# A change to a kernel

A Trainium2 kernel in raw Bass. Each change is traced through the code before it is run; then its result is given, and at the end why.

## The inputs

From the reference program:

~~~python
kernel_name = 'mk_xattn_ffn_d1_seqx_r4_293de5'
~~~

The reference program's inputs, by name, type and shape:

~~~text
x: float32 [2, 512, 512]
ctx_2048: float32 [2, 1024, 512]
L0_xattn_Wq: float32 [512, 512]
L0_xattn_bq: float32 [512]
L0_xattn_Wkv: float32 [512, 1024]
L0_xattn_bkv: float32 [1024]
L0_xattn_Wp: float32 [512, 512]
L0_xattn_bp: float32 [512]
L0_ffn_Wg: float32 [8, 512, 512]
L0_ffn_Wu: float32 [8, 512, 512]
L0_ffn_Wd: float32 [8, 512, 512]
L0_ffn_Wr: float32 [512, 8]
L0_ffn_temperature: float32 [1]
~~~

## The kernel

This version passes the check below. Parts that the changes do not touch are left out, as marked.

~~~python
import concourse.bass as bass
from concourse import mybir
from contextlib import ExitStack
import numpy as np
F32, F16, BF16 = mybir.dt.float32, mybir.dt.float16, mybir.dt.bfloat16
I16, I32 = mybir.dt.int16, mybir.dt.int32
ALU = mybir.AluOpType
ACT = mybir.ActivationFunctionType
AX = mybir.AxisListType
P = 128
T, S, D = 1024, 2048, 512
H, HD = 16, 32
HQ = 8
E, F = 8, 512
HALF = T // 2
DK = D // P
QT, KT = T // P, S // P
SG = S // 512
WS = 64.0
PS = 2.0 ** 14
SUBNORMAL = 2.0 ** 24
Q_BANKS = (4, 5, 7, 3)
LN255 = float(np.log(255.0))
HALVES = (slice(0, 2), slice(2, 4))
PASSES = ((0, 0), (0, 1), (1, 0))
LN_EPS = 1e-5
RSQRT_GUESS = 0x5F3759DF
GOLDEN_CENTER = float(1.0 / np.e)
GOLDEN_LOWER = float(0.5 - np.log(4.0 / 3.0))
GOLDEN_UPPER = 0.5
class Steps:
    def __init__(self, engine, sem, base=0, passed=None):
        self.engine, self.sem, self.base, self.n, self.passed = engine, sem, base, 0, passed
    def mark(self, instruction):
        self.n += 1
        instruction.then_inc(self.sem, 1)
        return self.n
    def after(self, n):
        self.engine.wait_ge(self.sem, self.base + n)
    def link(self, instruction):
        self.mark(instruction)
        self.engine.wait_ge(self.sem, self.base + self.n)
        if self.passed:
            self.passed()
def before(k, n):
    return max(k - n, 0) if isinstance(k, int) else k - n
def xattn_moe(nc, A_x, A_ctx, A_wq, A_bq, A_wkv, A_bkv, A_wp, A_bp, A_wg, A_wu, A_wd, A_wr, A_temp, out):
    x_t = A_x.rearrange("b (t p) d -> p (b t) d", p=P)
# ... lines 49 to 51 left out
    x1_rows = nc.dram_tensor("x1_rows", (T, 2 * D), F16, kind="Internal").ap()
    w_rows = [w.rearrange("e (c p) n -> e p c n", p=P) for w in (A_wg, A_wu, A_wd)]
    ctx = ExitStack()
    with ctx:
        def sb(name, shape, dt=F32):
            return ctx.enter_context(nc.sbuf_tensor(name, shape, dt))
        def sem(name):
            return ctx.enter_context(nc.semaphore(name))
# ... lines 60 to 62 left out
        spare = sb("spare", [P, 12288])
        work = sb("work", [P, 13824])
        resid = sb("resid", [P, QT, D])
        values_region = sb("values_region", [P, KT * D // 2])
        def view(region, at, words, dt, pattern=None, **dims):
            v = region[:, at:at + words]
            if dt != F32:
                v = v.bitcast(dt)
            return v.rearrange(pattern, **dims) if pattern else v
        key_parts = view(keys_region, 0, H * S // 4, F16, "p (h k) -> p h k", h=H // 2)
        q_int = view(query_region, 0, H * T // 4, F16, "p (h q) -> p h q", h=H // 2)
        v_int = view(values_region, 0, KT * D // 2, F16, "p (t d) -> p t d", t=KT)
        tok_T = view(token_region, 0, DK * T, F16, "p (k t) -> p k t", k=2 * DK)
        wkv_raw = view(token_region, 0, DK * 2 * D, F32, "p (c n) -> p c n", c=DK)
        wkv_hl = view(query_region, 0, DK * 2 * D, F16, "p (l c n) -> p l c n", l=2, c=DK)
        v_T = view(spare, 0, DK * S, F32, "p (m k) -> p m k", m=DK)
        wq_hl = view(spare, 8192, 2048, F16, "p (l c n) -> p l c n", l=2, c=DK)
        wp_raw = view(spare, 10240, 2048, F32, "p (c n) -> p c n", c=DK)
        ctx_T = view(work, 0, 8192, F16, "p (g s k t) -> p g s k t", g=SG, s=DK, k=2 * DK)
        ctx_raw = view(work, 8192, 2048, F32, "p (s d) -> p s d", s=DK)
        wq_raw = view(work, 8192, 2048, F32, "p (c n) -> p c n", c=DK)
        ctx_hl = view(work, 10240, 2048, F16, "p (s l d) -> p s l d", s=DK, l=2)
        bias_raw = view(work, 12288, 1024, F32, "p (n d) -> p n d", n=2)
        bias_hi = view(work, 13312, 512, F16, "p (n d) -> p n d", n=2)
        k_cut = [view(values_region, 512 * n, 512, F16, "p (h r d) -> p h r d", h=H, r=2) for n in range(2)]
        k_deq = [view(values_region, 1024 + 512 * n, 512, F32, "p (h d) -> p h d", h=H) for n in range(2)]
        k_int = [view(values_region, 2048 + 256 * n, 256, I16, "p (h d) -> p h d", h=H) for n in range(2)]
        x_norm = view(values_region, 2560, 512, F32)
        x_hl = view(values_region, 3072, 512, F16, "p (l d) -> p l d", l=2)
        bp_all = view(values_region, 3584, 512, F32)
        q_cut = [view(work, 12288 + 512 * n, 512, F16, "p (h r d) -> p h r d", h=H, r=2) for n in range(2)]
        q_i16 = [view(work, 13312 + 256 * n, 256, I16, "p (h d) -> p h d", h=H) for n in range(2)]
        v_i16 = view(work, 0, DK * S // 2, I16, "p (m k) -> p m k", m=DK)
        v_T_int = view(work, 4096, DK * S // 2, F16, "p (m k) -> p m k", m=DK)
        p_int = [view(work, 1024 * n, 1024, I16) for n in range(4)]
        p_bits = [view(work, 1024 * n, 1024, F16) for n in range(4)]
        staged = [view(spare, 6144 + 2048 * n, 2048, F32) for n in range(2)]
        p_T = [view(work, 4096 + 1024 * n, 1024, F16, "p (t q) -> p t q", t=KT) for n in range(4)]
        att = view(work, 8192, 512, F32)
        att_hl = view(work, 8704, 512, F16, "p (l d) -> p l d", l=2)
        att_T = view(work, 9216, 512, F16, "p (k t) -> p k t", k=2 * DK)
        q_now = view(work, 9728, 512, F16, "p (h q) -> p h q", h=H // 2)
        wp_hl = view(work, 10240, 2048, F16, "p (l c n) -> p l c n", l=2, c=DK)
        x1 = view(work, 12288, 512, F32)
        x1_norm = view(work, 12800, 512, F32)
        x1_hl = view(work, 13312, 512, F16, "p (l d) -> p l d", l=2)
        g_gt, g_eq = (view(work, 10240 + 512 * n, 512, F32, "p (t a b) -> p t a b", t=QT, a=E) for n in range(2))
        tok_w = view(work, 11264, QT * E * 5 // 2, BF16, "p (t e c) -> p t e c", t=QT, e=E)
        slot = view(work, 11424, QT * E, F32, "p (t e) -> p t e", t=QT)
        masks = view(work, 11488, (QT + 1) * E // 2, BF16)
        mask = masks[:, 0:QT * E].rearrange("p (t e) -> p t e", t=QT)
        w_raw = [view(spare, 2048 * m, 2048, F32, "p (c n) -> p c n", c=DK) for m in range(3)]
        w_hl = [[view(region, at + 2048 * m, 2048, F16, "p (l c n) -> p l c n", l=2, c=DK) for m in range(3)]
                for region, at in ((spare, 6144), (keys_region, 0))]
        y_out = view(keys_region, 6144, 2048, F32, "p (s d) -> p s d", s=DK)
        hid_T = [view(query_region, 2048 * c, 2048, F16, "p (l f t) -> p l f t", l=2, f=DK) for c in range(2)]
        x_sel_T = [view(work, 2048 * c, 2048, F16, "p (s k t) -> p s k t", s=DK, k=2 * DK) for c in range(2)]
        x_sel = [view(work, 4096 + 2048 * c, 2048, F16, "p (s n) -> p s n", s=DK) for c in range(2)]
        select = view(work, 8192, 2048, BF16, "p (t s) -> p t s", t=QT)
        e_work = resid[:, :, :].rearrange("p t d -> p (t d)")
        tanh_g = [view(e_work, 512 * n, 512, F32) for n in range(2)]
        gate_1 = [view(e_work, 1024 + 512 * n, 512, F32) for n in range(2)]
        hidden = [view(e_work, 2048 + 512 * n, 512, F32) for n in range(2)]
        scratch = sb("scratch", [P, P])
        bias_hl = sb("bias_hl", [P, 2, D], F16)
        bias_one = sb("bias_one", [P, P], F16)
        bv_col = sb("bv_col", [P, DK])
        wr_raw = sb("wr_raw", [P, DK, E])
        wr_hl = sb("wr_hl", [P, 2, DK, E], F16)
        temp = sb("temp", [P, 1])
        r_temp = sb("r_temp", [P, 1])
# ... lines 134 to 146 left out
        s_low = sb("s_low", [P, 2, 2])
        exp_bias = sb("exp_bias", [P, 2])
        p_sum = sb("p_sum", [P, H])
        p_rsum = sb("p_rsum", [P, HQ])
# ... lines 151 to 157 left out
        g_count = sb("g_count", [P, E])
        n_max = sb("n_max", [P, 1], I32)
        ones = sb("ones", [P, P], BF16)
        earlier = sb("earlier", [P, P], BF16)
        slot_row = sb("slot_row", [P, HALF], F16)
        token = sb("token", [P, 3, QT], I32)
        slot_now = sb("slot_now", [P, QT])
        slot_tok_f = sb("slot_tok_f", [P, DK])
        slot_tok = [sb(f"slot_tok{c}", [P, DK], I32) for c in range(2)]
        slot_w = [sb(f"slot_w{c}", [P, DK]) for c in range(2)]
        psum = ctx.enter_context(nc.psum_tensor("psum", [P, 8, 512], F32))
        def bank(b):
            return psum[:, b, :]
# ... lines 171 to 174 left out
        dve_passed, pe_passed, act_passed = sem("dve_passed"), sem("pe_passed"), sem("act_passed")
        const_ready = sem("const_ready")
        wkv_hi, wkv_ready, ctx_hi, ctx_cut = (sem(n) for n in ("wkv_hi", "wkv_ready", "ctx_hi", "ctx_cut"))
        ctxT_in = [sem(f"ctxT_in{t}") for t in range(DK)]
        bias_in, bias_cut, bias_ready = sem("bias_in"), sem("bias_cut"), sem("bias_ready")
        k_full, k_deq_ready, k_hi = sem("k_full"), sem("k_deq_ready"), sem("k_hi")
        k_out, k_cut_ready, kT_in = ([sem(f"{n}{b}") for b in range(2)] for n in ("k_out", "k_cut_ready", "kT_in"))
        v_full, v_max_done, v_scaled, v_rounded, v_halved, vT_in = (
            sem(n) for n in ("v_full", "v_max_done", "v_scaled", "v_rounded", "v_halved", "vT_in"))
        v_out = [sem(f"v_out{b}") for b in range(2)]
        ln_summed, ln_ready, x_norm_ready, x_hi, x_cut, xT_in, x_biased = (
            sem(n) for n in ("ln_summed", "ln_ready", "x_norm_ready", "x_hi", "x_cut", "xT_in", "x_biased"))
        wq_hi, wq_ready, wp_hi, wp_ready = (
            sem(n) for n in ("wq_hi", "wq_ready", "wp_hi", "wp_ready"))
        q_full = sem("q_full")
        q_out, q_cut_ready, qT_in = ([sem(f"{n}{b}") for b in range(2)] for n in ("q_out", "q_cut_ready", "qT_in"))
        scores_full, scores_taken, bias_made, exp_done = (
            sem(n) for n in ("scores_full", "scores_taken", "bias_made", "exp_done"))
        pv_done = sem("pv_done")
        probsT_in = [sem(f"probsT_in{b}") for b in range(4)]
        att_ready, att_cut, attT_in = (sem(n) for n in ("att_ready", "att_cut", "attT_in"))
        proj_full, proj_out, x1_added, x1T_in = (sem(n) for n in ("proj_full", "proj_out", "x1_added", "x1T_in"))
        att_hi, x1_normed, x1_hi, x1_cut = sem("att_hi"), sem("x1_normed"), sem("x1_hi"), sem("x1_cut")
        q_now_ready, x1_stats, pool_passed = (sem(n) for n in ("q_now_ready", "x1_stats", "pool_passed"))
        deviation_ready = sem("deviation_ready")
        logits_full = sem("logits_full")
        neg_exp, dist_ready, dist_exp = sem("neg_exp"), sem("dist_ready"), sem("dist_exp")
        tri_ready = sem("tri_ready")
        mask_ready, count_full, n_ready = sem("mask_ready"), sem("count_full"), sem("n_ready")
        w_in = [sem(f"w_in{m}") for m in range(3)]
        w_hi = [sem(f"w_hi{m}") for m in range(3)]
        w_ready = [sem(f"w_ready{m}") for m in range(3)]
        select_ready, list_full, slots_ready = sem("select_ready"), sem("list_full"), sem("slots_ready")
        gathered = [[sem(f"gathered{c}{t}") for t in range(DK)] for c in range(2)]
        selT_in = [sem(f"selT_in{c}") for c in range(2)]
        gate_full, up_full, tanh_ready = sem("gate_full"), sem("up_full"), sem("tanh_ready")
        hidden_ready = [sem(f"hidden_ready{b}") for b in range(2)]
# ... lines 212 to 218 left out
        def _(sp):
            def passed():
                sp.sem_inc(sp_passed, 1)
            def load_ctx(g):
                sp.dma_start(ctx_raw, ctx_g[bass.ds(g, 1)].rearrange("a p s d -> (a p) s d")).then_inc(ctx_in, 16)
            load_ctx(0)
            with nc.allow_non_contiguous_dma("small constants"):
                for row in (0, 32):
                    sp.dma_start(bias_raw[row:row + 1, 0, :], A_bkv[0:D].unsqueeze(0)).then_inc(bias_in, 16)
                    sp.dma_start(bias_raw[row:row + 1, 1, :], A_bq.unsqueeze(0)).then_inc(bias_in, 16)
                sp.dma_start(wkv_raw[:, :, 0:D], wkv_v[:, :, 0:D]).then_inc(wkv_in[0], 16)
                sp.dma_start(bv_col[:, :], A_bkv[D:2 * D].rearrange("(m p) -> p m", p=P)).then_inc(small_in, 16)
                sp.dma_start(wkv_raw[:, :, D:2 * D], wkv_v[:, :, D:2 * D]).then_inc(wkv_in[1], 16)
            def transpose_ctx(g):
                for t in range(DK):
                    if t in (0, DK // 2):
                        sp.wait_ge(ctx_cut, 2 * g + t // 2 + 1)
                        passed()
                    sp.dma_start_transpose(ctx_T[:, bass.ds(g, 1), t].rearrange("p a k t -> p (a k) t"),
                                           ctx_hl[:, t].rearrange("p l d -> p (l d)")).then_inc(ctxT_in[t], 16)
            def transpose_keys(i, b):
                sp.wait_ge(k_cut_ready[b], i + 1)
                passed()
                sp.dma_start_transpose(key_parts[:, :, bass.ds(i * 2 * P + b * P, P)], k_cut[b].rearrange("p h r d -> p (h r d)")
                                       ).then_inc(kT_in[b], 16)
            def transpose_x(j):
                sp.wait_ge(x_cut, j + 1)
                passed()
                sp.dma_start_transpose(tok_T[:, :, bass.ds(j * P, P)], x_hl.rearrange("p l d -> p (l d)")).then_inc(xT_in, 16)
            def key_pair(i):
                transpose_keys(i, 0)
                transpose_keys(i, 1)
                transpose_x(i)
# ... lines 252 to 272 left out
            for b in range(2):
                sp.wait_ge(kT_in[b], 16 * KT // 2)
            sp.wait_ge(xT_in, 16 * QT)
            sp.wait_ge(x_biased, QT)
            with sp.Fori(0, QT // 2) as i:
                for b in range(2):
                    sp.wait_ge(q_cut_ready[b], i + 1)
                    passed()
                    sp.dma_start_transpose(q_int[:, :, bass.ds(i * 2 * P + b * P, P)], q_cut[b].rearrange("p h r d -> p (h r d)")
                                           ).then_inc(qT_in[b], 16)
                sp.wait_ge(v_halved, i + 1)
                passed()
                sp.dma_start_transpose(v_int[:, :, bass.ds(i * P, P)], v_T_int[:, bass.ds(i, 1), :].rearrange("p a k -> p (a k)")
                                       ).then_inc(vT_in, 16)
            sp.wait_ge(vT_in, 16 * DK)
            def load_weights(k, e, matrices=range(3)):
                for m in matrices:
                    sp.wait_ge(w_ready[m], k)
                    passed()
                    src = w_rows[m][bass.ds(e, 1)].rearrange("a p c n -> (a p) c n")
                    sp.dma_start(w_raw[m], src).then_inc(w_in[m], 16)
            def transpose_attention(j):
                sp.wait_ge(att_cut, j + 1)
                passed()
                sp.dma_start_transpose(att_T, att_hl.rearrange("p l d -> p (l d)")).then_inc(attT_in, 16)
            def store_rows(j):
                sp.wait_ge(x1_cut, j + 1)
                passed()
                rows = x1_hl.rearrange("p l d -> p (l d)")
                sp.dma_start_transpose(tok_T[:, :, bass.ds(j * P, P)], rows).then_inc(x1T_in, 16)
                sp.dma_start(x1_rows[bass.ds(j * P, P), :], rows).then_inc(rows_stored, 16)
                sp.dma_start(out_rows[bass.ds(j * P, P), :], x1).then_inc(stored, 16)
            def transpose_tile(i, first, after_rows):
                for h in range(H):
                    u = H * i + h
                    sp.wait_ge(exp_done, u + 1)
                    passed()
                    if not first or h >= 4:
                        sp.wait_ge(pv_done, u - 3)
                        passed()
                    sp.dma_start_transpose(p_T[h % 4], p_bits[h % 4]).then_inc(probsT_in[h % 4], 16)
                    if first and h in (9, 11, 13):
                        sp.wait_ge(v_rounded, DK)
                        load_weights(0, 0, [(h - 9) // 2])
                    if h == 2 and after_rows:
                        store_rows(i - 2)
                    if h == 3 and not first:
                        transpose_attention(i - 1)
            transpose_tile(0, True, False)
            transpose_tile(1, False, False)
            with sp.Fori(2, QT) as i:
                transpose_tile(i, False, True)
            store_rows(QT - 2)
            transpose_attention(QT - 1)
            store_rows(QT - 1)
            def transpose_selected(i, par):
                for t in range(DK):
                    sp.wait_ge(gathered[par][t], 16 * i + 16)
                    if t == 0:
                        sp.wait_ge(up_full, DK * before(2 * i + par, 1))
                    passed()
                    sp.dma_start_transpose(x_sel_T[par][:, t], x_sel[par][:, t, :]).then_inc(selT_in[par], 16)
            def experts(k0):
                i0 = k0 // 2
                if k0:
                    load_weights(k0, 0)
                load_weights(k0 + 1, 1)
                transpose_selected(i0, 0)
                with sp.Fori(0, E // 2 - 1) as i:
                    transpose_selected(i + i0, 1)
                    load_weights(2 * i + 2 + k0, 2 * i + 2)
                    transpose_selected(i + 1 + i0, 0)
                    load_weights(2 * i + 3 + k0, 2 * i + 3)
                transpose_selected(E // 2 - 1 + i0, 1)
# ... lines 347 to 353 left out
        def _(pool):
            def passed():
                pool.sem_inc(pool_passed, 1)
            own = Steps(pool, pool_step)
# ... lines 358 to 377 left out
            def rsqrt_steps(own, var, y, t):
                own.link(nc.gpsimd.tensor_scalar(var, var, LN_EPS, None, ALU.add))
                own.link(nc.gpsimd.tensor_scalar(y.bitcast(I32), var.bitcast(I32), -0.5, float(RSQRT_GUESS), ALU.mult, ALU.add))
                for _ in range(3):
                    own.link(nc.gpsimd.tensor_tensor(t, y, y, ALU.mult))
                    own.link(nc.gpsimd.tensor_tensor(t, t, var, ALU.mult))
                    own.link(nc.gpsimd.tensor_scalar(t, t, -0.5, 1.5, ALU.mult, ALU.add))
                    own.link(nc.gpsimd.tensor_tensor(y, y, t, ALU.mult))
            def row(j):
                return resid[:, bass.ds(j, 1), :].rearrange("p a d -> p (a d)")
            def keys_low(j):
                for b in range(2):
                    pool.wait_ge(k_hi, 2 * j + b + 1)
                    nc.gpsimd.tensor_tensor(k_cut[b][:, :, 1, :], k_deq[b], k_cut[b][:, :, 0, :], ALU.subtract
                                            ).then_inc(k_cut_ready[b], 1)
            def x_low(j):
                pool.wait_ge(x_hi, j + 1)
                nc.gpsimd.tensor_tensor(x_hl[:, 1, :], x_norm, x_hl[:, 0, :], ALU.subtract).then_inc(x_cut, 1)
                nc.gpsimd.tensor_tensor(row(j), row(j), bp_all, ALU.add).then_inc(x_biased, 1)
            keys_low(0)
            pool.wait_ge(ln_summed, 1)
            own.mark(nc.gpsimd.tensor_copy(ln_mean[:, :], ln_mv[:, :, 0]))
            own.link(nc.gpsimd.tensor_copy(ln_a[:, :], ln_mv[:, :, 1]))
            rsqrt_steps(own, ln_a[:, :], ln_rstd[:, :], ln_b[:, :])
            pool.sem_inc(ln_ready, 1)
            pool.wait_ge(small_in, 64)
            x_low(0)
            with pool.Fori(1, QT) as j:
                keys_low(j)
                x_low(j)
            def queries_now(i, second):
                pairs = slice(DK * second, DK * second + DK)
                nc.gpsimd.tensor_copy(q_now[:, pairs, :], q_int[:, pairs, bass.ds(i * P, P)]).then_inc(q_now_ready, 1)
            norm_steps = 15
            def attention_lo(j):
                pool.wait_ge(att_hi, j + 1)
                nc.gpsimd.tensor_tensor(att_hl[:, 1, :], att, att_hl[:, 0, :], ALU.subtract).then_inc(att_cut, 1)
            def add_rows(j):
                for half in range(2):
                    columns = slice(256 * half, 256 * half + 256)
                    pool.wait_ge(proj_out, 2 * j + half + 1)
                    passed()
                    nc.gpsimd.tensor_tensor(x1[:, columns], x1[:, columns], row(j)[:, columns], ALU.add).then_inc(x1_added, 1)
            def deviation(j):
                add_rows(j)
                pool.wait_ge(x1_stats, j + 1)
                passed()
                own = Steps(pool, pool_step, norm_base + norm_steps * j, passed)
                own.link(nc.gpsimd.tensor_copy(ln1_var[:, :], ln1_mv[:, 1:2]))
                rsqrt_steps(own, ln1_var[:, :], ln1_y[:, :], ln1_t[:, :])
                assert own.n == norm_steps
            def normalise(j):
                deviation(j)
                nc.gpsimd.tensor_scalar(x1_norm, x1, ln1_mv[:, 0:1], ln1_y[:, :], ALU.subtract, ALU.mult).then_inc(x1_normed, 1)
                pool.wait_ge(x1_hi, j + 1)
                nc.gpsimd.tensor_tensor(x1_hl[:, 1, :], x1_norm, x1_hl[:, 0, :], ALU.subtract).then_inc(x1_cut, 1)
            def next_queries(i, second):
                pool.wait_ge(scores_full, 2 * H * (i - 1) + H * (1 + second))
                passed()
                queries_now(i, second)
            pool.wait_ge(wq_ready, 1)
            pool.wait_ge(qT_in[0], 16)
            queries_now(0, 0)
            queries_now(0, 1)
            own.base, own.n = own.base + own.n, 0
            pool.wait_ge(wp_hi, DK)
            for c in range(DK):
                own.link(nc.gpsimd.tensor_scalar(wp_raw[:, c, :], wp_raw[:, c, :], v_fold[:, c:c + 1], None, ALU.mult))
                nc.gpsimd.tensor_tensor(wp_hl[:, 1, c, :], wp_raw[:, c, :], wp_hl[:, 0, c, :], ALU.subtract).then_inc(wp_ready, 1)
            for b in range(2):
                pool.wait_ge(qT_in[b], 16 * QT // 2)
            next_queries(1, 0)
            norm_base = own.base + own.n
            with pool.Fori(0, QT - 2) as j:
                next_queries(j + 1, 1)
                attention_lo(j)
                next_queries(j + 2, 0)
                normalise(j)
            next_queries(QT - 1, 1)
            attention_lo(QT - 2)
            deviation(QT - 2)
            pool.sem_inc(deviation_ready, 1)
            def gather(i, par):
                k = 2 * i + par
                pool.wait_ge(slots_ready, k + 1)
                pool.wait_ge(selT_in[par], 64 * i)
                passed()
                for t in range(DK):
                    nc.gpsimd.indirect_dma_start(
                        x_sel[par][:, t, :], None, x1_rows, bass.IndirectOffsetOnAxis(ap=slot_tok[par][:, t:t + 1], axis=0)
                    ).then_inc(gathered[par][t], 16)
            def scatter(i, par):
                k = 2 * i + par
                for t in range(DK):
                    pool.wait_ge(y_ready[t % 2], 2 * k + t // 2 + 1)
                    if t == 0:
                        for other in y_added:
                            pool.wait_ge(other, 16 * k)
                    passed()
                    nc.gpsimd.indirect_dma_start(
                        out_rows, bass.IndirectOffsetOnAxis(ap=slot_tok[par][:, t:t + 1], axis=0), y_out[:, t, :], None,
                        compute_op=ALU.add).then_inc(y_added[t], 16)
            def experts(k0):
                i0 = k0 // 2
# ... lines 482 to 500 left out
        def _(act):
            def ctx_high(g):
                act.wait_ge(ctx_in, 16 * g + 16)
                for t in range(DK):
                    act.wait_ge(ctxT_in[t], 16 * g)
                act.sem_inc(act_passed, 1)
                for half in HALVES:
                    nc.scalar.activation(ctx_hl[:, half, 0, :], ctx_raw[:, half, :], ACT.Copy).then_inc(ctx_hi, 1)
            def wkv_high(n):
                act.wait_ge(wkv_in[n], 16)
                part = slice(n * D, (n + 1) * D)
                for half in HALVES:
                    nc.scalar.activation(wkv_hl[:, 0, half, part], wkv_raw[:, half, part], ACT.Copy, scale=WS).then_inc(wkv_hi, 1)
            ctx_high(0)
            act.wait_ge(const_ready, 3)
            act.wait_ge(bias_in, 64)
            nc.scalar.activation(bias_hl[0:1, :, :], bias_raw[0:1, :, :], ACT.Copy, scale=WS).then_inc(bias_cut, 1)
            wkv_high(0)
            nc.scalar.activation(bias_hi[32:33, :, :], bias_raw[32:33, :, :], ACT.Copy, scale=WS).then_inc(bias_cut, 1)
            wkv_high(1)
            act.wait_ge(small_in, 64)
            def key_group(g, following):
                for t in range(DK):
# ... lines 524 to 528 left out
                    nc.scalar.activation(v_T[:, t, bass.ds(g * 512, 512)], bank(2 + b), ACT.Identity,
                                         bias=bv_col[:, t:t + 1], scale=1.0 / WS).then_inc(v_out[b], 1)
                    if b:
                        j = 2 * g + t // 2
# ... lines 533 to 537 left out
            with act.Fori(0, SG - 1) as g:
                key_group(g, True)
            act.wait_ge(wq_in, 16)
            nc.scalar.activation(wq_hl[:, 0], wq_raw, ACT.Copy, scale=WS).then_inc(wq_hi, 1)
            key_group(SG - 1, False)
            act.wait_ge(v_scaled, 2)
            act.wait_ge(wp_in, 16)
            with act.Fori(0, QT // 2) as i:
                nc.scalar.activation(v_i16[:, bass.ds(i, 1), :].rearrange("p a k -> p (a k)"),
                                     v_T[:, bass.ds(i, 1), :].rearrange("p a k -> p (a k)"), ACT.Copy,
                                     scale=v_rstep[:, bass.ds(i, 1)]).then_inc(v_rounded, 1)
                nc.scalar.activation(wp_hl[:, 0, bass.ds(i, 1), :].rearrange("p a n -> p (a n)"),
                                     wp_raw[:, bass.ds(i, 1), :].rearrange("p a n -> p (a n)"), ACT.Copy,
                                     scale=v_fold[:, bass.ds(i, 1)]).then_inc(wp_hi, 1)
                for b in range(2):
                    act.wait_ge(q_out[b], i + 1)
# ... lines 554 to 556 left out
            def cut_weights(k, par, m):
                act.wait_ge(w_in[m], 16 * k + 16)
                nc.scalar.activation(w_hl[par][m][:, 0], w_raw[m], ACT.Copy, scale=WS).then_inc(w_hi[m], 1)
            def cut_attention(j):
                act.wait_ge(att_ready, 2 * j + 2)
                nc.scalar.activation(att_hl[:, 0, :], att, ACT.Copy).then_inc(att_hi, 1)
            def cut_rows(j):
                act.wait_ge(x1_normed, j + 1)
                act.wait_ge(x1T_in, 16 * j)
                act.wait_ge(rows_stored, 16 * j)
                nc.scalar.activation(x1_hl[:, 0, :], x1_norm, ACT.Copy).then_inc(x1_hi, 1)
            def take_projection(j, half):
                if half == 0:
                    act.wait_ge(stored, 16 * j)
                act.wait_ge(proj_full, 2 * j + half + 1)
                nc.scalar.activation(x1[:, 256 * half:256 * half + 256], bank(7)[:, 256:512], ACT.Copy, scale=1.0 / PS).then_inc(proj_out, 1)
            def attention_tile(i, first, after_rows):
                for h in range(H):
                    u = H * i + h
                    act.wait_ge(bias_made, u + 1)
                    if not first or h >= 4:
                        act.wait_ge(probsT_in[h % 4], 64 * i + 16 * (h // 4))
                    nc.scalar.activation(p_int[h % 4], staged[h % 2], ACT.Exp, bias=exp_bias[:, h % 2:h % 2 + 1], scale=-1.0,
                                         accum_out=p_sum[:, h:h + 1]).then_inc(exp_done, 1)
                    if h == 1 and after_rows:
                        cut_rows(i - 2)
                    if h == 3 and not first:
                        cut_attention(i - 1)
                    if h in (8, 12) and not first:
                        take_projection(i - 1, h // 12)
            attention_tile(0, True, False)
            attention_tile(1, False, False)
            with act.Fori(2, QT) as i:
                attention_tile(i, False, True)
            act.wait_ge(exp_done, H * QT)
            cut_weights(0, 0, 0)
            cut_rows(QT - 2)
            cut_attention(QT - 1)
            cut_weights(0, 0, 1)
            act.wait_ge(wp_ready, DK)
            cut_weights(0, 0, 2)
            cut_rows(QT - 1)
            act.wait_ge(logits_full, 1)
            nc.scalar.activation(g_inh[:, :, :], bank(2)[:, 0:QT * E].rearrange("p (t e) -> p t e", t=QT), ACT.Exp,
                                 scale=r_temp[:, 0:1]).then_inc(neg_exp, 1)
            act.wait_ge(dist_ready, 1)
            nc.scalar.activation(g_fb[:, :, :], g_dist[:, :, :], ACT.Exp, scale=-1.0 / 0.3).then_inc(dist_exp, 1)
            nc.scalar.activation(g_w[:, :, :], g_dist[:, :, :], ACT.Exp, scale=-1.0 / 0.1).then_inc(dist_exp, 1)
            def expert(i, par, following):
                k = 2 * i + par
                def hidden_hi(f):
                    act.wait_ge(hidden_ready[f % 2], 2 * k + f // 2 + 1)
                    nc.scalar.activation(hid_T[par][:, 0, f, :], hidden[f % 2], ACT.Copy).then_inc(hid_hi, 1)
                for f in range(DK):
# ... lines 611 to 613 left out
                    act.wait_ge(hidden_ready[f % 2], 2 * k + f // 2)
                    nc.scalar.activation(tanh_g[f % 2], bank(f % 2), ACT.Tanh, scale=0.5 / WS).then_inc(tanh_ready, 1)
                    if following and f in (1, 2):
                        cut_weights(k + 1, 1 - par, f - 1)
# ... lines 618 to 626 left out
            def experts(k0):
                i0 = k0 // 2
                if k0:
                    for m in range(3):
                        cut_weights(k0, 0, m)
                with act.Fori(0, E // 2 - 1) as i:
                    expert(i + i0, 0, True)
                    expert(i + i0, 1, True)
                expert(E // 2 - 1 + i0, 0, True)
                expert(E // 2 - 1 + i0, 1, False)
# ... lines 637 to 641 left out
        def _(dve):
            own = Steps(dve, dve_step)
            def heads(v):
                return v.rearrange("p (h d) -> p h d", h=H)
            def each(v):
                return v.unsqueeze(2).to_broadcast([P, H, HD])
            def ctx_low(g):
                for n, half in enumerate(HALVES):
                    dve.wait_ge(ctx_hi, 2 * g + n + 1)
                    dve.sem_inc(dve_passed, 1)
                    nc.vector.tensor_tensor(ctx_hl[:, half, 1, :], ctx_raw[:, half, :], ctx_hl[:, half, 0, :], ALU.subtract
                                            ).then_inc(ctx_cut, 1)
            def wkv_low(n):
                part = slice(n * D, (n + 1) * D)
                for m, half in enumerate(HALVES):
                    dve.wait_ge(wkv_hi, 2 * n + m + 1)
                    nc.vector.scalar_tensor_tensor(wkv_hl[:, 1, half, part], wkv_raw[:, half, part], WS, wkv_hl[:, 0, half, part],
                                                   ALU.mult, ALU.subtract).then_inc(wkv_ready, 1)
# ... lines 660 to 666 left out
            def keys(g, t, own):
                b = t % 2
                dve.wait_ge(k_full, 4 * g + t + 1)
                own.link(nc.vector.tensor_reduce(k_amax[:, :], heads(bank(b)), AX.X, ALU.max, apply_absolute_value=True))
                own.link(nc.vector.tensor_scalar(k_step[:, :], k_amax[:, :], 1.0 / 127.0, WS * 1e-8, ALU.mult, ALU.max))
                own.link(nc.vector.reciprocal(k_rstep[:, :], k_step[:, :]))
                nc.vector.tensor_tensor(k_int[b], heads(bank(b)), each(k_rstep[:, :]), ALU.mult).then_inc(k_out[b], 1)
                dve.wait_ge(k_out[b], 2 * g + t // 2 + 1)
                dve.wait_ge(k_cut_ready[b], 2 * g + t // 2)
                nc.vector.tensor_tensor(k_deq[b], k_int[b], each(k_step[:, :]), ALU.mult).then_inc(k_deq_ready, 1)
                dve.wait_ge(k_deq_ready, 4 * g + t + 1)
            def normalise_x(j):
                row = resid[:, bass.ds(j, 1), :].rearrange("p a d -> p (a d)")
                dve.wait_ge(ln_ready, 1)
                dve.wait_ge(x_cut, j)
                dve.sem_inc(dve_passed, 1)
                nc.vector.tensor_scalar(x_norm, row, ln_mean[:, bass.ds(j, 1)], ln_rstd[:, bass.ds(j, 1)],
                                        ALU.subtract, ALU.mult).then_inc(x_norm_ready, 1)
            def x_statistics(n, own):
                dve.wait_ge(x_in[n], 16)
                for t in range(n * QT // 2, (n + 1) * QT // 2):
                    own.mark(nc.vector.bn_stats(ln_stats[:, t, :], resid[:, t, :]))
                if n == 1:
                    dve.wait_ge(dve_step, own.base + own.n)
                    for t in range(QT):
                        ins = nc.vector.bn_aggr(ln_mv[:, t, :], ln_stats[:, t, :])
                    ins.then_inc(ln_summed, 1)
            def key_group(g, base, following, first=False):
                own = Steps(dve, dve_step, base)
                for t in range(DK):
# ... lines 697 to 758 left out
            def invert_sums(i, n, own):
                dve.wait_ge(exp_done, H * i + HQ * n + HQ)
                own.mark(nc.vector.reciprocal(p_rsum[:, :], p_sum[:, HQ * n:HQ * n + HQ]))
            def divide(i, n, own):
                dve.wait_ge(dve_step, own.base + own.n)
                dve.wait_ge(pv_done, H * i + HQ * n + HQ)
                if n == 0:
                    dve.wait_ge(att_cut, i)
                these = slice(HQ * n, HQ * n + HQ)
                nc.vector.scalar_tensor_tensor(heads(att)[:, these, :], bank(6 + n)[:, 0:HQ * HD].rearrange("p (h d) -> p h d", h=HQ),
                                               SUBNORMAL, p_rsum[:, :].unsqueeze(2).to_broadcast([P, HQ, HD]), ALU.mult, ALU.mult
                                               ).then_inc(att_ready, 1)
            def add_projection(j, half, source):
                columns = slice(256 * half, 256 * half + 256)
                dve.wait_ge(proj_full, 2 * j + half + 1)
                nc.vector.scalar_tensor_tensor(x1[:, columns], source, 1.0 / PS, resid[:, bass.ds(j, 1), columns].rearrange("p a d -> p (a d)"),
                                               ALU.mult, ALU.add).then_inc(x1_added, 1)
            def half_statistics(j, half, own):
                dve.wait_ge(x1_added, 2 * j + half + 1)
                own.mark(nc.vector.bn_stats(ln1_stats[:, half, :], x1[:, 256 * half:256 * half + 256]))
            def mean_and_variance():
                nc.vector.bn_aggr(ln1_mv[:, :], ln1_stats[:, :, :].rearrange("p n s -> p (n s)")).then_inc(x1_stats, 1)
            def cut_weights(k, par, m):
                dve.wait_ge(w_hi[m], k + 1)
                nc.vector.scalar_tensor_tensor(w_hl[par][m][:, 1], w_raw[m], WS, w_hl[par][m][:, 0],
                                               ALU.mult, ALU.subtract).then_inc(w_ready[m], 1)
            def attention_tile(i, base, first):
                own = Steps(dve, dve_step, base)
                for h in range(H):
# ... lines 788 to 808 left out
                    nc.vector.scalar_tensor_tensor(exp_bias[:, h % 2:h % 2 + 1], s_low[:, h % 2, 0:1], s_low[:, h % 2, 1:2], ln255[:, :],
                                                   ALU.min, ALU.add).then_inc(bias_made, 1)
                    if h == 15 and not first:
                        own.after(statistics)
# ... lines 813 to 822 left out
            def rows_low(j):
                dve.wait_ge(x1_hi, j + 1)
                nc.vector.tensor_tensor(x1_hl[:, 1, :], x1_norm, x1_hl[:, 0, :], ALU.subtract).then_inc(x1_cut, 1)
            dve.wait_ge(deviation_ready, 1)
            nc.vector.tensor_scalar(x1_norm, x1, ln1_mv[:, 0:1], ln1_y[:, :], ALU.subtract, ALU.mult).then_inc(x1_normed, 1)
            rows_low(QT - 2)
            divide(QT - 1, 1, own)
# ... lines 830 to 848 left out
            own.link(nc.vector.tensor_scalar(y, y, 1.0 / scale, None, ALU.mult))
            nc.vector.tensor_scalar(x1_norm, x1, mean, y, ALU.subtract, ALU.mult).then_inc(x1_normed, 1)
            rows_low(QT - 1)
            cut_weights(0, 0, 2)
            def tokens(v):
                return v.unsqueeze(2).to_broadcast([P, QT, E])
# ... lines 855 to 909 left out
            def select_tokens(own, e, first_slot):
                own.link(nc.vector.tensor_scalar(slot_now[:, :], slot[:, :, bass.ds(e, 1)].rearrange("p t a -> p (t a)"),
                                                 float(-first_slot), None, ALU.add))
                for t in range(QT):
                    ins = nc.vector.tensor_scalar(select[:, t, :], slot_row[:, :], slot_now[:, t:t + 1], None, ALU.is_equal)
                ins.then_inc(select_ready, 1)
            def slots(own, i, par):
                k = 2 * i + par
                dve.wait_ge(list_full, k + 1)
                dve.wait_ge(y_added[DK - 1], 16 * before(k, 1))
                parts = bank(7)[:, 0:5 * DK].rearrange("p (s c) -> p s c", c=5)
                own.link(nc.vector.tensor_reduce(slot_tok_f[:, :], parts[:, :, 0:2], AX.X, ALU.add))
                own.mark(nc.vector.tensor_copy(slot_tok[par][:, :], slot_tok_f[:, :]))
                nc.vector.tensor_reduce(slot_w[par][:, :], parts[:, :, 2:5], AX.X, ALU.add).then_inc(slots_ready, 1)
            def expert(i, par, base, e, first_slot, following):
                own = Steps(dve, dve_step, base)
                k = 2 * i + par
                after = (i, 1) if par == 0 else (i + 1, 0)
                def hidden_lo(f):
                    dve.wait_ge(hid_hi, DK * k + f + 1)
                    nc.vector.tensor_tensor(hid_T[par][:, 1, f, :], hidden[f % 2], hid_T[par][:, 0, f, :], ALU.subtract
                                            ).then_inc(hid_cut, 1)
# ... lines 932 to 971 left out
        def _(pe):
            def product(out, lhs, rhs, pieces=range(DK), start=True, stop=True):
                terms = [(c, a, b) for c in pieces for a, b in PASSES]
                for n, (c, a, b) in enumerate(terms):
                    ins = nc.tensor.matmul(out, lhs(a, c), rhs(b, c), start=start and n == 0, stop=stop and n == len(terms) - 1)
                return ins
            def add_bias(out, n):
                return nc.tensor.matmul(out, bias_one[0:33, :], bias_hl[0:33, n, :], start=False, stop=True)
            def keys(g, t):
                b = t % 2
                pe.wait_ge(ctxT_in[t], 16 * g + 16)
                pe.wait_ge(wkv_ready, 2)
                pe.wait_ge(k_out[b], 2 * g + t // 2)
                product(bank(b), lambda a, c: ctx_T[:, bass.ds(g, 1), t, a * DK + c, :].rearrange("p a t -> p (a t)"),
                        lambda b, c: wkv_hl[:, b, c, 0:D], stop=False)
                pe.wait_ge(const_ready, 3)
                pe.wait_ge(bias_ready, 1)
                add_bias(bank(b), 0).then_inc(k_full, 1)
            def values_T(g, t):
                b = t % 2
                for n in range(2, DK):
                    pe.wait_ge(ctxT_in[n], 16 * g + 16)
                pe.wait_ge(wkv_ready, 4)
                pe.wait_ge(v_out[b], 2 * g + t // 2)
                product(bank(2 + b), lambda a, c: wkv_hl[:, a, c, D + t * P:D + t * P + P],
                        lambda b, c: ctx_T[:, bass.ds(g, 1), :, b * DK + c, :].rearrange("p a s t -> p (a s) t")).then_inc(v_full, 1)
# ... lines 998 to 1007 left out
            with pe.Fori(0, QT // 4) as i:
                for n in range(4):
# ... lines 1010 to 1012 left out
                    if n == 3:
                        pe.wait_ge(v_out[1], 2 * SG)
                    pe.wait_ge(xT_in, 16 * t + 16)
                    pe.sem_inc(pe_passed, 1)
                    product(bank(Q_BANKS[n]), lambda a, c: tok_T[:, a * DK + c, bass.ds(t * P, P)], lambda b, c: wq_hl[:, b, c, :], stop=False)
                    add_bias(bank(Q_BANKS[n]), 1).then_inc(q_full, 1)
                for b in range(2):
                    pe.wait_ge(q_out[b], 2 * i + 1)
            for b in range(2):
                pe.wait_ge(kT_in[b], 16 * KT // 2)
            def values(i, h, after=False):
                n = h // HQ
                if h % HQ == 0:
                    pe.wait_ge(att_ready, 2 * i + n)
                if h in (6, 10) and after:
                    pe.wait_ge(proj_out, 2 * (i - 1) + (1 if h == 6 else 2))
                if not after and h == 0:
                    pe.wait_ge(vT_in, 16 * DK)
                pe.wait_ge(probsT_in[h % 4], 64 * i + 16 * (h // 4 + 1))
                at = h % HQ * HD
                for t in range(KT):
                    ins = nc.tensor.matmul(bank(6 + n)[:, at:at + HD], p_T[h % 4][:, t, :],
                                           v_int[:, t, h * HD:h * HD + HD], start=t == 0, stop=t == KT - 1)
                ins.then_inc(pv_done, 1)
            def project(out, j, first, columns):
                if first:
                    pe.wait_ge(wp_ready, DK)
                    pe.wait_ge(attT_in, 16 * j + 16)
                return product(out, lambda a, c: att_T[:, a * DK + c, :], lambda b, c: wp_hl[:, b, c, columns])
            def after_attention(j, h):
                if h in (8, 9, 12, 13):
                    half, piece = (h - 8) // 4, h % 4
                    if piece == 0:
                        pe.wait_ge(proj_out, 2 * j + half)
                    ins = project(bank(7)[:, 256 + piece * P:256 + piece * P + P], j, h == 8,
                                  slice(256 * half + piece * P, 256 * half + piece * P + P))
                    if piece:
                        ins.then_inc(proj_full, 1)
            def scores(i, h, first):
                u = H * i + h
                rows = slice(64 * (h % 2), 64 * (h % 2) + 64)
                if h % (H // 2) == 0:
                    pe.wait_ge(q_now_ready, 2 * i + h // (H // 2) + 1)
                if first and h == 0:
                    for b in range(2):
                        pe.wait_ge(q_out[b], QT // 2)
                for c in range(2):
                    n = 2 * h + c
                    if n >= 3:
                        pe.wait_ge(scores_taken, 2 * u + c - 2)
                    elif not first:
                        pe.wait_ge(scores_taken, 2 * u + c - (1, 1, 4)[n])
                    for piece in (2 * c, 2 * c + 1):
                        ins = nc.tensor.matmul(bank(2 * (n % 3) + piece % 2), q_now[rows, h // 2, :],
                                               key_parts[rows, h // 2, piece * 512:piece * 512 + 512], start=True, stop=True)
                    ins.then_inc(scores_full, 1)
            def attention_tile(i, first):
                for h in range(H):
                    scores(i, h, first)
                    if h >= 4:
                        values(i, h - 4, not first)
                    elif not first:
                        values(i - 1, h - 4 + H, True)
                    if not first:
                        after_attention(i - 1, h)
# ... lines 1078 to 1080 left out
            def logits(t):
                return product(bank(2)[:, t * E:t * E + E], lambda a, c: tok_T[:, a * DK + c, t * P:t * P + P],
                               lambda b, c: wr_hl[:, b, c, :])
# ... lines 1084 to 1089 left out
            for half in range(2):
                project(bank(half)[:, 0:256], QT - 1, half == 0, slice(256 * half, 256 * half + 256)).then_inc(proj_full, 1)
            pe.wait_ge(x1T_in, 16 * QT)
            logits(QT - 1).then_inc(logits_full, 1)
# ... lines 1094 to 1099 left out
            def list_slots(i, par, e):
                k = 2 * i + par
                pe.wait_ge(select_ready, k + 1)
                pe.wait_ge(slots_ready, k)
                for s in range(DK):
                    for t in range(QT):
                        ins = nc.tensor.matmul(bank(7)[:, 5 * s:5 * s + 5], select[:, t, s * P:s * P + P],
                                               tok_w[:, t, bass.ds(e, 1), :].rearrange("p a c -> p (a c)"),
                                               start=t == 0, stop=t == QT - 1)
                ins.then_inc(list_full, 1)
# ... lines 1110 to 1127 left out
                def down_product(t, pieces):
                    return product(bank(4 + t % 3), lambda a, d: hid_T[par][:, a, d, t * P:t * P + P],
                                   lambda b, d: down[:, b, d, :], pieces=pieces, start=0 in pieces, stop=DK - 1 in pieces)
# ... lines 1131 to 1141 left out
            def experts(k0):
                i0 = k0 // 2
                list_slots(i0, 0, 0)
                with pe.Fori(0, E // 2 - 1) as i:
                    expert(i + i0, 0, 2 * i, True)
                    expert(i + i0, 1, 2 * i + 1, True)
                expert(E // 2 - 1 + i0, 0, E - 2, True)
                expert(E // 2 - 1 + i0, 1, E - 1, False)
# ... lines 1150 to 1153 left out
_INS = ['x', 'ctx_2048', 'L0_xattn_Wq', 'L0_xattn_bq', 'L0_xattn_Wkv', 'L0_xattn_bkv', 'L0_xattn_Wp', 'L0_xattn_bp',
        'L0_ffn_Wg', 'L0_ffn_Wu', 'L0_ffn_Wd', 'L0_ffn_Wr', 'L0_ffn_temperature']
def kernel(**inputs):
# ... lines 1157 to 1162 left out
    for name in _INS:
        a = _np.ascontiguousarray(inputs[name])
        arrays[f"in_{name}_dram"] = a
        args.append(nc.dram_tensor(f"in_{name}_dram", a.shape, _mybir.dt.from_np(a.dtype), kind="ExternalInput").ap())
    out = nc.dram_tensor("out_0_dram", (2, 512, 512), _mybir.dt.float32, kind="ExternalOutput").ap()
# ... lines 1168 to 1171 left out
~~~

## The check

Each version is built for the chip and then run in the instruction-level simulator with its race detector on. The run must end, and the outputs must be finite and agree with the reference within bounds. A version can fail by a data race, a semaphore race, a deadlock, NaN or inf, wrong values, a read of memory that it has not written, or a refusal by the build. The simulator fills memory that was never written with NaN and refuses most reads of bytes that still belong to an earlier tile.

## Change 1, to the kernel above

~~~diff
--- before.py
+++ after.py
@@ -3,7 +3,7 @@
 from contextlib import ExitStack
 import numpy as np
 F32, F16, BF16 = mybir.dt.float32, mybir.dt.float16, mybir.dt.bfloat16
-I16, I32 = mybir.dt.int16, mybir.dt.int32
+U8, I16, I32 = mybir.dt.uint8, mybir.dt.int16, mybir.dt.int32
 ALU = mybir.AluOpType
 ACT = mybir.ActivationFunctionType
 AX = mybir.AxisListType
@@ -94,10 +94,13 @@
         q_i16 = [view(work, 13312 + 256 * n, 256, I16, "p (h d) -> p h d", h=H) for n in range(2)]
         v_i16 = view(work, 0, DK * S // 2, I16, "p (m k) -> p m k", m=DK)
         v_T_int = view(work, 4096, DK * S // 2, F16, "p (m k) -> p m k", m=DK)
-        p_int = [view(work, 1024 * n, 1024, I16) for n in range(4)]
-        p_bits = [view(work, 1024 * n, 1024, F16) for n in range(4)]
+        p_int = [view(work, 1024 * n, 1024, I16) for n in range(3)] + [view(work, 3072, 512, U8, "p (k c) -> p c k", c=2)]
+        p_bits = [view(work, 1024 * n, 1024, F16) for n in range(3)] + [view(work, 3072, 512, F16)]
+        pair_T = view(work, 3584, 512, F16, "p (t q) -> p t q", t=KT // 2)
+        pair_bytes = view(work, 3584, 512, U8, "p (t q c) -> p c t q", t=KT // 2, c=2)
         staged = [view(spare, 6144 + 2048 * n, 2048, F32) for n in range(2)]
         p_T = [view(work, 4096 + 1024 * n, 1024, F16, "p (t q) -> p t q", t=KT) for n in range(4)]
+        p_T_int = view(work, 4096 + 3072, 1024, I16, "p (c t q) -> p c t q", t=KT // 2, c=2)
         att = view(work, 8192, 512, F32)
         att_hl = view(work, 8704, 512, F16, "p (l d) -> p l d", l=2)
         att_T = view(work, 9216, 512, F16, "p (k t) -> p k t", k=2 * DK)
@@ -190,7 +193,7 @@
         q_out, q_cut_ready, qT_in = ([sem(f"{n}{b}") for b in range(2)] for n in ("q_out", "q_cut_ready", "qT_in"))
         scores_full, scores_taken, bias_made, exp_done = (
             sem(n) for n in ("scores_full", "scores_taken", "bias_made", "exp_done"))
-        pv_done = sem("pv_done")
+        pv_done, unpacked = sem("pv_done"), sem("unpacked")
         probsT_in = [sem(f"probsT_in{b}") for b in range(4)]
         att_ready, att_cut, attT_in = (sem(n) for n in ("att_ready", "att_cut", "attT_in"))
         proj_full, proj_out, x1_added, x1T_in = (sem(n) for n in ("proj_full", "proj_out", "x1_added", "x1T_in"))
@@ -308,9 +311,12 @@
                     sp.wait_ge(exp_done, u + 1)
                     passed()
                     if not first or h >= 4:
-                        sp.wait_ge(pv_done, u - 3)
+                        if h % 4 == 3:
+                            sp.wait_ge(unpacked, 4 * i + h // 4)
+                        else:
+                            sp.wait_ge(pv_done, u - 3)
                         passed()
-                    sp.dma_start_transpose(p_T[h % 4], p_bits[h % 4]).then_inc(probsT_in[h % 4], 16)
+                    sp.dma_start_transpose(pair_T if h % 4 == 3 else p_T[h % 4], p_bits[h % 4]).then_inc(probsT_in[h % 4], 16)
                     if first and h in (9, 11, 13):
                         sp.wait_ge(v_rounded, DK)
                         load_weights(0, 0, [(h - 9) // 2])
@@ -412,14 +418,19 @@
             def attention_lo(j):
                 pool.wait_ge(att_hi, j + 1)
                 nc.gpsimd.tensor_tensor(att_hl[:, 1, :], att, att_hl[:, 0, :], ALU.subtract).then_inc(att_cut, 1)
-            def add_rows(j):
-                for half in range(2):
-                    columns = slice(256 * half, 256 * half + 256)
-                    pool.wait_ge(proj_out, 2 * j + half + 1)
+            def unpack(i, h, first=False):
+                pool.wait_ge(probsT_in[3], 64 * i + 16 * (h // 4 + 1))
+                passed()
+                if not first:
+                    pool.wait_ge(pv_done, H * i + h - 3)
                     passed()
-                    nc.gpsimd.tensor_tensor(x1[:, columns], x1[:, columns], row(j)[:, columns], ALU.add).then_inc(x1_added, 1)
+                nc.gpsimd.tensor_copy(p_T_int, pair_bytes).then_inc(unpacked, 1)
+            def add_rows(j, half):
+                columns = slice(256 * half, 256 * half + 256)
+                pool.wait_ge(proj_out, 2 * j + half + 1)
+                passed()
+                nc.gpsimd.tensor_tensor(x1[:, columns], x1[:, columns], row(j)[:, columns], ALU.add).then_inc(x1_added, 1)
             def deviation(j):
-                add_rows(j)
                 pool.wait_ge(x1_stats, j + 1)
                 passed()
                 own = Steps(pool, pool_step, norm_base + norm_steps * j, passed)
@@ -446,17 +457,33 @@
                 nc.gpsimd.tensor_tensor(wp_hl[:, 1, c, :], wp_raw[:, c, :], wp_hl[:, 0, c, :], ALU.subtract).then_inc(wp_ready, 1)
             for b in range(2):
                 pool.wait_ge(qT_in[b], 16 * QT // 2)
+            unpack(0, 3, True)
             next_queries(1, 0)
+            unpack(0, 7)
+            unpack(0, 11)
             norm_base = own.base + own.n
             with pool.Fori(0, QT - 2) as j:
                 next_queries(j + 1, 1)
+                unpack(j, 15)
                 attention_lo(j)
+                unpack(j + 1, 3)
                 next_queries(j + 2, 0)
+                add_rows(j, 0)
+                unpack(j + 1, 7)
+                add_rows(j, 1)
+                unpack(j + 1, 11)
                 normalise(j)
             next_queries(QT - 1, 1)
+            unpack(QT - 2, 15)
             attention_lo(QT - 2)
+            unpack(QT - 1, 3)
+            add_rows(QT - 2, 0)
+            unpack(QT - 1, 7)
+            add_rows(QT - 2, 1)
+            unpack(QT - 1, 11)
             deviation(QT - 2)
             pool.sem_inc(deviation_ready, 1)
+            unpack(QT - 1, 15)
             def gather(i, par):
                 k = 2 * i + par
                 pool.wait_ge(slots_ready, k + 1)
@@ -576,7 +603,8 @@
                     act.wait_ge(bias_made, u + 1)
                     if not first or h >= 4:
                         act.wait_ge(probsT_in[h % 4], 64 * i + 16 * (h // 4))
-                    nc.scalar.activation(p_int[h % 4], staged[h % 2], ACT.Exp, bias=exp_bias[:, h % 2:h % 2 + 1], scale=-1.0,
+                    scores = staged[h % 2].rearrange("p (c k) -> p c k", c=2) if h % 4 == 3 else staged[h % 2]
+                    nc.scalar.activation(p_int[h % 4], scores, ACT.Exp, bias=exp_bias[:, h % 2:h % 2 + 1], scale=-1.0,
                                          accum_out=p_sum[:, h:h + 1]).then_inc(exp_done, 1)
                     if h == 1 and after_rows:
                         cut_rows(i - 2)
@@ -1028,7 +1056,10 @@
                     pe.wait_ge(proj_out, 2 * (i - 1) + (1 if h == 6 else 2))
                 if not after and h == 0:
                     pe.wait_ge(vT_in, 16 * DK)
-                pe.wait_ge(probsT_in[h % 4], 64 * i + 16 * (h // 4 + 1))
+                if h % 4 == 3:
+                    pe.wait_ge(unpacked, 4 * i + h // 4 + 1)
+                else:
+                    pe.wait_ge(probsT_in[h % 4], 64 * i + 16 * (h // 4 + 1))
                 at = h % HQ * HD
                 for t in range(KT):
                     ins = nc.tensor.matmul(bank(6 + n)[:, at:at + HD], p_T[h % 4][:, t, :],
~~~

### Trace

1. The diff, in order.
 - `U8` is added.
 - `p_int[3]` becomes a uint8 view of words 3072–3583, and `p_bits[3]` an F16 view of the same 512 words.
 - `pair_T` and `pair_bytes` view words 3584–4095. `p_T_int` is an int16 view of `p_T[3]`, words 7168–8191.
 - Semaphore `unpacked` is added.
 - SP: for h%4==3 it waits on `unpacked`, and the destination is `pair_T`.
 - Pool: `unpack` is added and `add_rows` is split by half. Unpacks are interleaved before, inside and after the j loop.
 - ACT: the input of every fourth head is viewed as (c k).
 - PE: `values` waits on `unpacked` for those heads.

2. Layout. ACT pairs input (c,k), key 1024c+k, with output byte 2k+c. Both shapes are [P,2,1024], and 2048 bytes fill 512 words exactly. The transpose treats pair k as one 2-byte element, so it lands at partition k%128, block t=k//128 of 8. `pair_bytes` reads byte c of (t,q), which is key 1024c+128t+p. `p_T_int` puts it at c·8+t. PE reads `p_T[3][:, t, :]` with `v_int[:, t, ...]`, block t meaning keys 128t+p. For c=1, t=0 this is block 8, key 1024+p. The mapping closes.

3. Do the values fit in a byte? The exponent is -staged + min + ln255, from `s_low` under `ALU.min` and `ln255`. The peak is 255 with an exp error of about 165 ULP, roughly 255.0025, and it rounds to 255. The lines that make `s_low` are partly left out, but the printed min of two entries and the constant agree with this bound. As int16 the unpacked value is 0..255, the same fp16 subnormal that `SUBNORMAL` expects. The accumulator output sums the fp32 results, and splitting the free dimension does not change which elements are summed.

4. Operands. The ScalarE output is in SBUF, where a 1-byte dtype may start anywhere. GpSimd reads and writes SBUF only, with three free dimensions on each side. Its fp32 conversion is exact below 256. The transpose stays 2-byte, SBUF destination, 128 partitions. Every DMA transpose here is still issued from SP, so no second stream appears. Space: no tensor grows, since all new views lie inside `work`.

5. Can a byte pair read as F16 hurt? A high byte of 252–255 or 124–127 (keys 1024 and up) makes an fp16 inf or NaN pattern. A row peak of 255 in the upper half gives 0xFF in the high byte. The transpose only moves bytes, and the next reader is `pair_bytes` in uint8, so arithmetic never sees the NaN. Whether the simulator objects to a NaN pattern carried by a DMA is not stated. The bytes have been written, so this is a residual risk and not a shown fault.

6. WAR and RAW on the four buffers.
 - `pair_T`: transpose (0,7) waits unpacked≥1, transpose (1,3) waits ≥4, and (7,15) waits 28+3=31. Each is the count after the previous unpack.
 - `p_T[3]`: unpack (0,7) waits pv_done≥4 (head 3 done), (1,3) waits 16, (7,15) waits 124 (head 11 of tile 7). Each equals the last reader.
 - PE: values (0,3) waits 1, (1,3) waits 5, (7,15) waits 32, the total number of unpacks (8·4).
 - `p_bits[3]`: ACT still waits `probsT_in[3]`≥64i+16(h//4), so transpose h-4 has finished reading.

7. First use. Words 7168–8191 also hold `v_T_int`, and 3584–4095 hold `v_i16`. SP executes `sp.wait_ge(vT_in, 16 * DK)` before any p transpose, and unpack (0,3) waits 16 on `probsT_in[3]`. The v transposes have therefore landed, and these were preceded by `v_halved`. The last uses also precede `x_sel` and `x_sel_T`. The gather waits `slots_ready`, which follows `list_full` on PE after values (7,15), hence after unpack 32. It closes.

8. Could `probsT_in[3]` be met by other increments? Transposes (i,h) and (i,h+4) are separated by the unpack of (i,h), so only one is in flight. The DMA rule in the Trainium skill (DMA: Bandwidth & Descriptors), that two in-flight DMAs on one semaphore can satisfy a wait early, is not triggered.

9. Deadlock, tile 0. Pool: unpack(0,3), then `next_queries(1,0)` waits scores_full≥16. PE issues scores(0,7) before values(0,3), so 16 arrives. Unpack(0,7) waits pv_done 4, and values(0,7) needs it at h=11. Unpack(0,11) is needed at h=15. Then j=0 waits scores_full 32: scores(0,15) is issued ahead of values(0,11).

10. Tile 1, loop j=0. Unpack(0,15) serves values(0,15) at PE h=3. attention_lo(0) waits att_hi 1, from ACT after exp(1,3). That needs att_ready 2, hence pv_done 16, already possible. DVE's `divide` placement is left out. ACT stops at h=3 until it happens, with two `staged` buffers, so it must lie by about h=5, earlier than PE's new stop at h=7. Unpack(1,3) follows, and SP issued transpose (1,3) before it waits in transpose_attention(0).

11. Next: `next_queries(2,0)` waits 48, scores(1,7), which precedes the PE stop. add_rows(0,0) waits proj_out 1: ACT h=8, PE projection at h=9, before values(1,7) at h=11. Unpack(1,7) then lets PE reach h=12, and exp(1,12) with the h=13 projection give proj_out 2. add_rows(0,1) runs, then unpack(1,11), in time for PE h=15. No cycle. x1_added order stays 2j+half+1. The row order is preserved, since Pool adds half 0 first and the only new step between the halves is unpack(1,7), whose inputs come earlier than exp(1,12).

12. normalise(0) waits x1_stats 1 (DVE h=15; scores(1,15) precedes values(1,11)) and x1_hi 1, given by ACT after exp(2,1). For that PE needs scores(2,1), before values(1,15), and q_now_ready 5, already given. So Pool is released before unpack(1,15) is demanded at PE tile 2, h=3. Store_rows at SP h=2 waits x1_cut, which this releases too. A middle trip j=3 has the same shape.

13. Tail. Deviation(6) needs x1_stats 7 from DVE tile 7, h=15, independent of unpack(7,15). Then `deviation_ready`, then unpack(7,15) with probsT_in[3]≥512 and pv_done≥124, both reachable. DVE's divide(7,1) follows rows_low(6), which ACT serves. `pool_step` counts are unchanged: `norm_base` is taken after the same steps. Left-out lines cannot be judged for uses of `pool_passed`; the printed ones only increment it.

14. Weighing. Every reuse has a matching count, and the interleave on Pool shows no cycle. The riskiest new access is Pool's write of `p_T_int` against PE's matmul reads, closed by `pool.wait_ge(pv_done, H * i + h - 3)` and `pe.wait_ge(unpacked, ...)`. What remains is the NaN-like F16 pattern in the transpose. The forecast is a pass.

Verdict before the run: it passes the check (chance of passing: 70 in 100).

### Result

The version produced NaN or inf.

~~~text
NonfiniteError: work has 4058 nan elements, 3.09600830078125%
~~~

## Trying a fix

Step 5 named it. 4058 is 3.09600830078125% of 131072, exactly 128 partitions times the 1024 F16 elements of `p_bits[3]` in `work`: byte pairs read as floats by the transpose. A repair needs integer 2-byte types at its source and its destination `pair_T`.

~~~diff
--- before.py
+++ after.py
@@ -96,6 +96,6 @@
         v_T_int = view(work, 4096, DK * S // 2, F16, "p (m k) -> p m k", m=DK)
         p_int = [view(work, 1024 * n, 1024, I16) for n in range(3)] + [view(work, 3072, 512, U8, "p (k c) -> p c k", c=2)]
-        p_bits = [view(work, 1024 * n, 1024, F16) for n in range(3)] + [view(work, 3072, 512, F16)]
-        pair_T = view(work, 3584, 512, F16, "p (t q) -> p t q", t=KT // 2)
+        p_bits = [view(work, 1024 * n, 1024, F16) for n in range(3)] + [view(work, 3072, 512, I16)]
+        pair_T = view(work, 3584, 512, I16, "p (t q) -> p t q", t=KT // 2)
         pair_bytes = view(work, 3584, 512, U8, "p (t q c) -> p c t q", t=KT // 2, c=2)
         staged = [view(spare, 6144 + 2048 * n, 2048, F32) for n in range(2)]
~~~

An int16 pattern has no NaN, and the transpose moves the same 2-byte elements, so `pair_bytes` reads the same keys and no count, wait or address changes. The new risk is the type: the other printed transposes use F16, and the build may refuse int16. Rounding to a byte and the unpack order are now tested for the first time, and either could hide a second fault. Chance of passing: 77 in 100.

The patched version passed the check.

The run confirms that nothing else fails the check once the two views are int16; it was not run on a chip. The same bytes move by the same transpose, so the patch corrects a type label and quiets the check, and gives nothing up. "exactly 128 partitions times the 1024 F16 elements of `p_bits[3]`" fits `pair_T` equally. Since no run changed one view alone, "at its source and its destination" is unproven.

## Why change 1 failed

The message gives a NaN count in `work` that fits an F16 view of the packed bytes, and the patch that changes only the type of the two views passes. Together they show the rule that decides the case: non-finite data that a DMA moves under a float type is refused, even where the DMA only moves bytes. Before the change each 2-byte element held one value of 0 to 255, zero or subnormal as fp16. The Trainium skill (DMA: Bandwidth & Descriptors) limits the transpose to 2-byte elements and names bf16 and fp16 for its ucode path. It moves data without computing on it, and the build accepted int16, so a chip would likely give the same bytes under either label (not run).

The trace in hindsight. Step 5 had the right place and arithmetic. It then rested on "arithmetic never sees the NaN" and left the rest as "a residual risk and not a shown fault". The check fails a version when NaN or inf turns up, and it does not limit that to arithmetic. The three other `p_bits` views show the contrast: their high byte is always zero, and that protection ends when a second value fills it.

Step 14 named this risk last and still forecast a pass. Step 4 checked the transpose for element size, destination and partitions, but not for what its dtype makes of the bytes. The patched version keeps the counts of steps 6 to 13, which agrees with their finding of no race or deadlock.

To carry over. When a change packs bytes into a buffer viewed as a float type, work out which bit patterns each element can hold and check every access under that type, pure moves included. If the exponent bits can all be set, this checker can report NaN or inf unless the view is an integer one.
